# A change to a kernel

A Trainium2 kernel in Tile. Each change is traced through the code before it is run; then its result is given, and at the end why.

## The inputs

From the reference program:

~~~python
kernel_name = 'mk_xattn_seq_d1_seqx_r4_088bf2'
_drawn_inputs = setup_inputs
def setup_inputs(seed: int=0):
    np.random.seed(seed)
    _w = jnp.asarray
    def _rec_inputs():
        import jax
        import jax.numpy as jnp
        _rk = jax.random.key(seed)
        x = -0.000719 + 1.001 * jax.random.normal(jax.random.fold_in(_rk, 1), (8, 112, 320), jnp.float32)
        _lenS = 112 - jax.random.randint(jax.random.fold_in(_rk, 7), (8,), 0, max(1, 112 // 4) + 1, jnp.int32)
        _lenS2 = 375 - jax.random.randint(jax.random.fold_in(_rk, 8), (8,), 0, max(1, 375 // 4) + 1, jnp.int32)
        _ctx_2048P = jax.random.normal(jax.random.fold_in(_rk, 11), (8, 16, 512), jnp.float32)
        _ctx_2048c = jax.random.dirichlet(jax.random.fold_in(_rk, 511), 0.3 * jnp.ones((16,), jnp.float32), (8, 375))
        _ctx_2048t = jnp.einsum('bsk,bkd->bsd', _ctx_2048c, _ctx_2048P)
        _ctx_2048t = _ctx_2048t * jax.lax.rsqrt(jnp.mean(jnp.square(_ctx_2048t)) + 1e-12) * 0.953939
        ctx_2048 = 0.00257118 + 0.99863 * (_ctx_2048t + 0.3 * jax.random.normal(jax.random.fold_in(_rk, 611), (8, 375, 512), jnp.float32))
        fside_S_0 = jax.random.uniform(jax.random.fold_in(_rk, 12), (112,), jnp.float32, 0.0, 0.999706)
        return (x, ctx_2048, fside_S_0)
    x, ctx_2048, fside_S_0 = _rec_inputs()
    def _L0_xattn_setup():
        import jax, jax.numpy as jnp
        import numpy as np
        HEADS = 20
        NUM_TOKENS = 4
        IP_SCALE = 1.0
        SEM_SCALE = 0.5
        RESCALE = 1.0
        EPS = 1e-12
        def _l2norm(x, axis=-1):
            n = jnp.sqrt(jnp.sum(x * x, axis=axis, keepdims=True))
            return x / jnp.maximum(n, EPS)
        key = jax.random.key(seed)
        ks = jax.random.split(key, 10)
        B, S, C = (2, 256, 320)
        T, E = (81, 512)
        inp = {'hidden_states': jax.random.normal(ks[0], (B, S, C), jnp.float32), 'encoder_hidden_states': jax.random.normal(ks[1], (B, T, E), jnp.float32), 'spatial_mask': jax.random.uniform(ks[2], (S,), jnp.float32), 'W_q': jax.random.normal(ks[3], (C, C), jnp.float32) * C ** (-0.5), 'W_k': jax.random.normal(ks[4], (E, C), jnp.float32) * E ** (-0.5), 'W_v': jax.random.normal(ks[5], (E, C), jnp.float32) * E ** (-0.5), 'W_k_ip': jax.random.normal(ks[6], (E, C), jnp.float32) * E ** (-0.5), 'W_v_ip': jax.random.normal(ks[7], (E, C), jnp.float32) * E ** (-0.5), 'W_out': jax.random.normal(ks[8], (C, C), jnp.float32) * C ** (-0.5), 'b_out': jnp.zeros((C,), jnp.float32)}
        return inp
    _L0_xattn_all = _L0_xattn_setup()
    _L0_xattn_in = {k: v for k, v in _L0_xattn_all.items() if k in ('W_q', 'W_k', 'W_v', 'W_k_ip', 'W_v_ip', 'W_out', 'b_out')}
    del _L0_xattn_all
    return {'x': x, 'ctx_2048': ctx_2048, 'fside_S_0': fside_S_0, 'L0_xattn_W_q': _L0_xattn_in['W_q'], 'L0_xattn_W_k': _L0_xattn_in['W_k'], 'L0_xattn_W_v': _L0_xattn_in['W_v'], 'L0_xattn_W_k_ip': _L0_xattn_in['W_k_ip'], 'L0_xattn_W_v_ip': _L0_xattn_in['W_v_ip'], 'L0_xattn_W_out': _L0_xattn_in['W_out'], 'L0_xattn_b_out': _L0_xattn_in['b_out']}
def setup_inputs(seed=0):
    import zlib
    import numpy as np
    out = dict(_drawn_inputs(seed))
    spreads = {'L0_xattn_b_out': (0.0, 0.1)}
    factors = {}
    for name, (base, spread) in spreads.items():
        noise = np.random.default_rng([zlib.crc32(name.encode()), seed]).standard_normal(out[name].shape)
        drawn = base * np.exp(spread * noise) if base else spread * noise
        out[name] = jnp.asarray(drawn.astype(out[name].dtype))
    for name, factor in factors.items():
        out[name] = (out[name] * factor).astype(out[name].dtype)
    return out
~~~

## The kernel

This version passes the check below.

~~~python
from contextlib import ExitStack
import concourse.bass as bass
import concourse.tile as tile
from concourse import mybir
from concourse.masks import make_identity
from concourse._compat import with_exitstack
F32 = mybir.dt.float32
AF = mybir.ActivationFunctionType
ALU = mybir.AluOpType
AX = mybir.AxisListType
HEADS = 20
NIP = 4
SEM_SCALE = 0.5
EPS = 1e-12
@with_exitstack
def kernel_body(
    ctx: ExitStack,
    tc: tile.TileContext,
    x: bass.AP,
    ehs: bass.AP,
    smask: bass.AP,
    w_q: bass.AP,
    w_k: bass.AP,
    w_v: bass.AP,
    w_k_ip: bass.AP,
    w_v_ip: bass.AP,
    w_out: bass.AP,
    b_out: bass.AP,
    out: bass.AP,
):
    nc = tc.nc
    P = 128
    B, S, C = x.shape
    T, E = ehs.shape[1:]
    H = HEADS
    D = C // H
    TT = T - NIP
    NT = (T + P - 1) // P
    TP = NT * P
    NE = E // P
    HC = P // D
    NC = (C + P - 1) // P
    CP = NC * P
    FULL = C // P
    REST = C - FULL * P
    RG = 32
    HN = H * NIP
    VW = NIP + 1 + D
    UW = TT + VW
    UV = UW - D
    SCALE = D ** -0.5
    N = B * NIP
    GROUP = 4
    NG = H // GROUP
    BLK = TP // RG
    QN = P // RG
    WC = [UW - c * P for c in range(NT)]
    GCOL = [sum(WC[:c]) for c in range(NT + 1)]
    GW = GCOL[NT]
    UCOL = QN * GW
    assert (H, D, NC, NT, P) == (20, 16, 3, 3, 128) and RG == 2 * D
    groups = [[i * HC + 2 * a + r for a in range(GROUP)] for i in range(2) for r in range(2)]
    groups.append([2 * HC + a for a in range(GROUP)])
    const = ctx.enter_context(tc.tile_pool(name="const", bufs=1))
    io = ctx.enter_context(tc.tile_pool(name="io", bufs=2))
    work = ctx.enter_context(tc.tile_pool(name="work", bufs=2))
    small = ctx.enter_context(tc.tile_pool(name="small", bufs=3))
    dram = ctx.enter_context(tc.tile_pool(name="dram", bufs=2, space=bass.MemoryType.DRAM))
    ps_qd = ctx.enter_context(tc.tile_pool(name="ps_qd", bufs=4, space=bass.MemoryType.PSUM))
    ps_sc = ctx.enter_context(tc.tile_pool(name="ps_sc", bufs=2, space=bass.MemoryType.PSUM))
    ps_mm = ctx.enter_context(tc.tile_pool(name="ps_mm", bufs=2, space=bass.MemoryType.PSUM))
    def bank(name, spare=False):
        if spare:
            return ps_sc.tile([P, 512], F32, tag="sc", name=name)
        return ps_mm.tile([P, 512], F32, tag="mm", name=name)
    engines = {mybir.EngineType.PE, mybir.EngineType.SP, mybir.EngineType.DVE}
    ctx.enter_context(tc.manual_schedule(engines=engines))
    prologue = ctx.enter_context(ExitStack())
    prologue.enter_context(tc.manual_schedule())
    x_sb = const.tile([S, B, C], F32, tag="x_sb", name="x_sb")
    wq_sb = const.tile([P, NC, CP], F32, tag="wq_sb", name="wq_sb")
    wk_sb = const.tile([P, NE, CP], F32, tag="wk_sb", name="wk_sb")
    wv_sb = const.tile([P, NE, C + REST], F32, tag="wv_sb", name="wv_sb")
    wip = work.tile([P, UCOL], F32, tag="u", name="wip")
    wkip_sb = wip[:, : NE * CP].rearrange("p (e f) -> p e f", f=CP)
    wvip_sb = wip[:, NE * CP : NE * (CP + C)].rearrange("p (e f) -> p e f", f=C)
    wo_sb = const.tile([P, NC, C], F32, tag="wo_sb", name="wo_sb")
    ip_sb = const.tile([N, E], F32, tag="ip_sb", name="ip_sb")
    sm_sb = const.tile([S, 1], F32, tag="sm_sb", name="sm_sb")
    bias_sb = const.tile([S, C], F32, tag="bias_sb", name="bias_sb")
    def load_channels(eng, t, w):
        eng.dma_start(t[:, :FULL, :C], w[: FULL * P, :].rearrange("(i p) f -> p i f", p=P))
        eng.dma_start(t[:REST, FULL, :C], w[FULL * P :, :])
    def load_embed(eng, t, w):
        eng.dma_start(t[:, :, :C], w.rearrange("(e p) f -> p e f", p=P))
    def spread(eng, t):
        v = t[:, :, FULL * P :].rearrange("p k (a r d) -> p k a r d", r=2, d=D)
        for a in (3, 2, 1):
            eng.tensor_copy(v[:, :, a, 0, :], v[:, :, a // 2, a % 2, :])
        eng.memset(v[:, :, :, 1, :], 0.0)
    def load_ctx(b):
        ct = io.tile([P, NT, E], F32, tag="ct", name=f"ct_{b}")
        for c in range(NT):
            rows = min(P, T - c * P)
            some = rows - rows % 16
            nc.sync.dma_start(ct[:some, c, :], ehs[b, c * P : c * P + some, :])
            if some < rows:
                nc.sync.dma_start(ct[some:rows, c, :], ehs[b, c * P + some : c * P + rows, :])
        return ct
    loaded = {0: load_ctx(0)}
    nc.scalar.dma_start(ip_sb, ehs[:, TT:, :])
    wv_in = work.tile([P, BLK, P], F32, tag="xgT", name="wv_in")
    wv_in = wv_in.rearrange("p j k -> p (j k)")[:, : NE * C].rearrange("p (e f) -> p e f", f=C)
    load_embed(nc.sync, wv_in, w_v)
    nc.sync.dma_start(x_sb[:, 0, :], x[0])
    load_channels(nc.sync, wq_sb, w_q)
    load_embed(nc.sync, wk_sb, w_k)
    loaded[1] = load_ctx(1)
    ident = const.tile([P, P], F32, tag="ident", name="ident")
    make_identity(nc, ident)
    nc.gpsimd.memset(wq_sb[REST:, FULL, :], 0.0)
    half = const.tile([P, P], F32, tag="half", name="half")
    nc.gpsimd.memset(half, 1.0)
    for q in range(QN):
        nc.gpsimd.memset(half[q * RG : (q + 1) * RG, q * RG : (q + 1) * RG], 0.5)
    hmask = const.tile([P, HC], F32, tag="hmask", name="hmask")
    nc.vector.tensor_reduce(
        hmask, ident.rearrange("p (h d) -> p h d", d=D), AX.X, ALU.add
    )
    nc.vector.tensor_scalar_mul(hmask, hmask, SCALE)
    emask = const.tile([P, 2], F32, tag="emask", name="emask")
    nc.vector.tensor_reduce(
        emask, hmask.rearrange("p (g r) -> p r g", r=2), AX.X, ALU.add
    )
    ug = const.tile([P, GCOL[NT]], F32, tag="ug", name="ug")
    for c in range(NT):
        nc.gpsimd.memset(ug[:, GCOL[c + 1] - D - 1 : GCOL[c + 1] - D], 1.0)
        nc.gpsimd.memset(ug[:, GCOL[c + 1] - D : GCOL[c + 1]], 0.0)
    NX = 2
    x_ring = []
    for i in range(NX):
        xt = const.tile([P, QN, TP], F32, tag=f"xg_{i}", name=f"xg_{i}")
        nc.gpsimd.memset(xt, 0.0)
        x_ring.append(xt)
    attn_ring = []
    for i in range(2):
        attn_ring.append(const.tile([S, CP], F32, tag=f"attn_{i}", name=f"attn_{i}"))
    k3 = const.tile([P, NT, GROUP, 2, D], F32, tag="k3", name="k3")
    def more_constants():
        nc.gpsimd.memset(k3[:, :, :, 1, :], 0.0)
        nc.gpsimd.memset(wo_sb[REST:, FULL, :], 0.0)
        for at in attn_ring:
            nc.gpsimd.memset(at[:, C:], 0.0)
    ipT = const.tile([P, NE, N], F32, tag="ipT", name="ipT")
    ipnT = const.tile([P, NE, N], F32, tag="ipnT", name="ipnT")
    kipb = const.tile([P, NC, B, HC, NIP], F32, tag="kipb", name="kipb")
    vipd = dram.tile([N, C], F32, tag="vipd", name="vipd", bufs=1)
    def order_values():
        wv_by = wv_sb[:, :, :C].rearrange("p e (a g d) -> p e a g d", g=NG, d=D)
        for i in range(FULL):
            nc.vector.tensor_copy(
                wv_by[:, :, :, 2 * i : 2 * i + 2, :],
                wv_in[:, :, i * P : (i + 1) * P].rearrange("p e (a r d) -> p e a r d", r=2, d=D),
            )
        nc.vector.tensor_copy(
            wv_by[:, :, :, 2 * FULL, :],
            wv_in[:, :, FULL * P :].rearrange("p e (a d) -> p e a d", d=D),
        )
    def normalised_prompts():
        sq = work.tile([N, E], F32, tag="ipn", name="ipsq", bufs=1)
        ss = small.tile([N, 1], F32, tag="ipss", name="ipss", bufs=1)
        nc.vector.tensor_tensor_reduce(
            out=sq, in0=ip_sb, in1=ip_sb, scale=1.0, scalar=0.0, op0=ALU.mult, op1=ALU.add,
            accum_out=ss,
        )
        nc.vector.tensor_scalar_max(ss, ss, EPS * EPS)
        rn = small.tile([N, 1], F32, tag="iprn", name="iprn", bufs=1)
        nc.scalar.activation(rn, ss, AF.Sqrt)
        nc.vector.reciprocal(rn, rn)
        ipn = work.tile([N, E], F32, tag="ipn", name="ipn", bufs=1)
        nc.vector.tensor_scalar(ipn, ip_sb, rn, 0.5, op0=ALU.mult, op1=ALU.mult)
        yield
        for src, dst, n in ((ipn, ipnT, "n"), (ip_sb, ipT, "r")):
            ps = bank(f"ps_ipT{n}")
            for e in range(NE):
                nc.tensor.transpose(
                    ps[:, e * N : (e + 1) * N], src[:, e * P : (e + 1) * P], ident[:N, :N]
                )
            nc.vector.tensor_copy(
                dst, ps[:, : NE * N].rearrange("p (e n) -> p e n", n=N)
            )
        yield
    def prompt_projections():
        spread(nc.gpsimd, wkip_sb)
        for i in range(NC):
            ps = bank(f"ps_kip{i}")
            for e in range(NE):
                nc.tensor.matmul(
                    ps[:, :N],
                    wkip_sb[:, e, i * P : (i + 1) * P],
                    ipT[:, e, :],
                    start=(e == 0),
                    stop=(e == NE - 1),
                )
            kip = work.tile([P, N], F32, tag="kip", name=f"kip_{i}")
            nc.scalar.copy(kip, ps[:, :N])
            nc.vector.tensor_tensor(
                kipb[:, i],
                kip.rearrange("p (b n) -> p b n", n=NIP).unsqueeze(2).to_broadcast([P, B, HC, NIP]),
                hmask.unsqueeze(1).unsqueeze(3).to_broadcast([P, B, HC, NIP]),
                ALU.mult,
            )
            yield
        ps = bank("ps_vip")
        for e in range(NE):
            nc.tensor.matmul(
                ps[:N, :C], ipT[:, e, :], wvip_sb[:, e, :], start=(e == 0), stop=(e == NE - 1)
            )
        vip = work.tile([N, C], F32, tag="vip", name="vip", bufs=1)
        nc.scalar.copy(vip, ps[:N, :C])
        yield
        nc.sync.dma_start(vipd, vip)
        yield
    queries = {}
    pairs = [[0]] + [list(range(b, min(b + 2, B))) for b in range(1, B, 2)]
    def project_queries(bs):
        n = len(bs)
        xT = work.tile([P, NC, 2 * S], F32, tag="xT", name=f"xT_{bs[0]}", bufs=1)
        qT = work.tile([P, NC, 2 * S], F32, tag="qT", name=f"qT_{bs[0]}", bufs=2)
        qm = work.tile([P, NC, 2, 2 * S], F32, tag="qm", name=f"qm_{bs[0]}", bufs=2)
        for j, b in enumerate(bs):
            queries[b] = (qT, qm, j)
        nc.gpsimd.memset(xT[REST:, FULL, :], 0.0)
        for i in range(NC):
            cn = min(P, C - i * P)
            if bs[0] == 0:
                ps = ps_qd.tile([P, 512], F32, tag="qd", name=f"ps_x_0_{i}")
            else:
                ps = bank(f"ps_x_{bs[0]}_{i}", spare=bs[0] > 1 and i > 0)
            for j, b in enumerate(bs):
                nc.tensor.transpose(
                    ps[:cn, j * S : (j + 1) * S], x_sb[:, b, i * P : i * P + cn], ident[:S, :S]
                )
            nc.scalar.copy(xT[:cn, i, : n * S], ps[:cn, : n * S])
            yield
        for i in range(NC):
            ps = bank(f"ps_q_{bs[0]}_{i}")
            for j in range(NC):
                nc.tensor.matmul(
                    ps[:, : n * S],
                    wq_sb[:, j, i * P : (i + 1) * P],
                    xT[:, j, : n * S],
                    start=(j == 0),
                    stop=(j == NC - 1),
                )
            for r in range(2 if i < FULL else 1):
                nc.vector.tensor_scalar_mul(
                    qm[:, i, r, : n * S], ps[:, : n * S], emask[:, r : r + 1]
                )
            nc.scalar.copy(qT[:, i, : n * S], ps[:, : n * S])
            yield
    st = {}
    def load_next(b):
        if 2 <= b < B:
            loaded[b] = load_ctx(b)
    def begin(b):
        s = st[b] = dict(ct=loaded.pop(b))
        s["ctxT"] = work.tile([P, NE, TP], F32, tag="ctxT", name=f"ctxT_{b}")
        nc.gpsimd.memset(s["ctxT"][:, :, T:], 0.0)
        s["kT"] = work.tile([P, NC, TT], F32, tag="kT", name=f"kT_{b}")
        s["vext"] = work.tile([P, NT, C + REST], F32, tag="vext", name=f"vext_{b}", bufs=1)
        s["k3"] = k3
        s["vd"] = dram.tile([TP, C], F32, tag="vd", name=f"vd_{b}")
        s["u"] = work.tile([P, UCOL], F32, tag="u", name=f"u_{b}")
        s["vr"] = work.tile([P, BLK, NG, D], F32, tag="vr", name=f"vr_{b}")
        s["ipl"] = work.tile([S, H, NIP], F32, tag="ipl", name=f"ipl_{b}")
        s["ss"] = work.tile([S, H], F32, tag="ss", name=f"ss_{b}")
        s["pvs"] = work.tile([S, H, VW], F32, tag="pvs", name=f"pvs_{b}")
        s["vip"] = work.tile([S, NIP, H, D], F32, tag="vipb", name=f"vip_{b}")
    def region(b, c):
        u = st[b]["u"].rearrange("p (q w) -> p q w", w=GW)
        return u[:, :, GCOL[c] : GCOL[c + 1]]
    def transposed_context(b):
        begin(b)
        s = st[b]
        ct, ctxT = s["ct"], s["ctxT"]
        for c in range(NT):
            rows = min(P, TT - c * P)
            ps = bank(f"ps_c_{b}_{c}", spare=b > 1 and c > 0)
            for e in range(NE):
                nc.tensor.transpose(
                    ps[:, e * P : e * P + rows],
                    ct[:rows, c, e * P : (e + 1) * P],
                    ident[:rows, :rows],
                )
            o = ctxT[:, :, c * P : c * P + rows]
            i = ps.rearrange("p (e t) -> p e t", t=P)[:, :, :rows]
            if c % 2 and b < 1:
                nc.vector.tensor_copy(o, i)
            else:
                nc.scalar.copy(o, i)
            yield
    def awake(n, end=False):
        if end:
            ps = ps_qd.tile([P, 512], F32, tag="qd", name=f"ps_w_{n}")
        else:
            ps = bank(f"ps_w_{n}", spare=True)
        for _ in range(n):
            nc.tensor.matmul(ps[:, :P], ident, ident, start=True, stop=True)
    def first_gram():
        ctxT = st[0]["ctxT"]
        banks = []
        for c in range(NT):
            banks.append(ps_qd.tile([P, 512], F32, tag="qd", name=f"ps_g_0_{c}"))
            if c == NT - 1:
                nc.gpsimd.tensor_copy(ctxT[:, :, TT:T], ipnT[:, :, :NIP])
            c0, c1 = c * P, min(c * P + P, T)
            for r in range(c + 1):
                for e in range(NE):
                    nc.tensor.matmul(
                        banks[r][:, c0 - r * P : c1 - r * P],
                        ctxT[:, e, r * P : (r + 1) * P],
                        ctxT[:, e, c0:c1],
                        start=(e == 0),
                        stop=(e == NE - 1),
                    )
                if c == NT - 1:
                    doubled(banks[r], r)
                yield
    def doubled(ps, c):
        t0 = c * P
        k = min(P, TT - t0)
        g = ug[:, GCOL[c] : GCOL[c] + T - t0]
        nc.scalar.mul(g, ps[:, : T - t0], 2.0)
        nc.gpsimd.tensor_tensor(g[:, :k], g[:, :k], half[:, :k], ALU.mult)
    def gram(b):
        ctxT = st[b]["ctxT"]
        nc.gpsimd.tensor_copy(ctxT[:, :, TT:T], ipnT[:, :, b * NIP : (b + 1) * NIP])
        for c in range(NT):
            t0 = c * P
            ps = bank(f"ps_g_{b}_{c}")
            for e in range(NE):
                nc.tensor.matmul(
                    ps[:, : T - t0],
                    ctxT[:, e, t0 : t0 + P],
                    ctxT[:, e, t0:T],
                    start=(e == 0),
                    stop=(e == NE - 1),
                )
            doubled(ps, c)
            yield
    def gram_to_groups(b, blocks):
        for q in blocks:
            for a in range(GROUP):
                nc.sync.dma_start(
                    st[b]["u"][a * RG : (a + 1) * RG, q * GW : (q + 1) * GW],
                    ug[q * RG : (q + 1) * RG, :],
                )
    def keys(b):
        s = st[b]
        for i in range(NC):
            ps = bank(f"ps_k_{b}_{i}")
            if 0 < b < B - 1 and i == FULL:
                for c in range(NT):
                    rows = min(P, TT - c * P)
                    nc.tensor.transpose(
                        ps[:, c * P : c * P + rows],
                        s["k3"][:rows, c].rearrange("p a r d -> p (a r d)"),
                        ident[:rows, :rows],
                    )
                nc.scalar.copy(s["kT"][:, i, :], ps[:, :TT])
                yield
                return
            for e in range(NE):
                nc.tensor.matmul(
                    ps[:, :TT],
                    wk_sb[:, e, i * P : (i + 1) * P],
                    s["ctxT"][:, e, :TT],
                    start=(e == 0),
                    stop=(e == NE - 1),
                )
            nc.scalar.copy(s["kT"][:, i, :], ps[:, :TT])
            yield
    def values(b):
        s = st[b]
        ctxT, vext = s["ctxT"], s["vext"]
        w = C + REST if 0 < b < B - 1 else C
        for c in range(NT):
            ps = bank(f"ps_v_{b}_{c}")
            for e in range(NE):
                nc.tensor.matmul(
                    ps[:, :w],
                    ctxT[:, e, c * P : (c + 1) * P],
                    wv_sb[:, e, :w],
                    start=(e == 0),
                    stop=(e == NE - 1),
                )
            nc.scalar.copy(vext[:, c, :w], ps[:, :w])
            if w > C and c == NT - 1:
                nc.gpsimd.tensor_copy(
                    s["k3"][:, :, :, 0, :],
                    vext[:, :, C:].rearrange("p c (a d) -> p c a d", d=D),
                )
            yield
    def values_to_dram(b, eng, c0=0, c1=NT):
        eng.dma_start(
            st[b]["vd"][c0 * P : c1 * P].rearrange("(c p) x -> p c x", p=P),
            st[b]["vext"][:, c0:c1, :C],
        )
    def values_to_groups(b):
        s = st[b]
        w = NG * D
        for a in range(GROUP):
            nc.sync.dma_start(
                s["vr"][a * RG : (a + 1) * RG].rearrange("p j g d -> p j (g d)"),
                s["vd"][:, a * w : (a + 1) * w].rearrange("(j i) x -> i j x", i=RG),
            )
    def prompt_values(b):
        nc.sync.dma_start(
            st[b]["vip"].rearrange("p n h d -> p (n h d)"),
            vipd[b * NIP : (b + 1) * NIP, :].rearrange("n c -> (n c)").partition_broadcast(S),
        )
    def placed(b, g):
        s = st[b]
        for c in range(NT):
            nc.gpsimd.tensor_copy(
                region(b, c)[:, :, UV - c * P :], s["vr"][:, c * QN : (c + 1) * QN, g, :]
            )
    def prompt_logits(b):
        s = st[b]
        qT, _, j = queries[b]
        ps = bank(f"ps_ip_{b}", spare=b == B - 1)
        for i in range(NC):
            heads = slice(0, HC, 1) if i < FULL else slice(0, HC, 2)
            hn = min(HC, H - i * HC)
            nc.tensor.matmul(
                ps[:S, i * HC * NIP : (i * HC + hn) * NIP],
                qT[:, i, j * S : (j + 1) * S],
                kipb[:, i, b, heads, :],
                start=True,
                stop=True,
            )
        nc.scalar.copy(s["ipl"], ps[:S, :HN].rearrange("p (h n) -> p h n", n=NIP))
        yield
    def scores(b, g, a, early=False):
        s = st[b]
        _, qm, j = queries[b]
        i, r = g // 2, g % 2
        if early and (g + a // 2) % 2:
            ps = ps_qd.tile([P, 512], F32, tag="qd", name=f"ps_s_{b}_{g}_{a}")
        elif b == B - 1 and g > 1 and a < 2:
            ps = bank(f"ps_s_{b}_{g}_{a}")
        else:
            ps = ps_sc.tile([P, 512], F32, tag="sc", name=f"ps_s_{b}_{g}_{a}")
        nc.tensor.matmul(
            ps[:S, :TT],
            qm[a * RG : (a + 1) * RG, i, r, j * S : (j + 1) * S],
            s["kT"][a * RG : (a + 1) * RG, i, :],
            start=True,
            stop=True,
        )
        s["sc", g, a] = ps
    def probabilities(b, g, a):
        s = st[b]
        ps = s.pop(("sc", g, a))
        nmx = small.tile([S, 1], F32, tag="nmx", name=f"nmx_{b}_{g}_{a}", bufs=4)
        nc.vector.tensor_reduce(nmx, ps[:S, :TT], AX.X, ALU.max, negate=True)
        if ("p", g) not in s:
            s["p", g] = work.tile([S, GROUP, TT], F32, tag="p", name=f"p_{b}_{g}", bufs=3)
        p = s["p", g][:, a, :]
        nc.scalar.activation(p, ps[:S, :TT], AF.Exp, bias=nmx)
        xg = x_ring[(b * NG + g) % NX]
        nc.sync.dma_start(
            xg[a * RG : a * RG + S // QN, :, :TT], p
        )
    def transposed(b, g):
        xg = x_ring[(b * NG + g) % NX]
        xT = work.tile([P, BLK, P], F32, tag="xgT", name=f"xgT_{b}_{g}")
        nc.vector.transpose(
            xT.rearrange("p j (k q) -> p q j k", q=QN),
            xg.rearrange("p q (j k) -> p q j k", k=RG),
        )
        st[b]["xT", g] = xT
    def multiplied(b, g):
        s = st[b]
        xT = s.pop(("xT", g))
        banks = []
        for a in range(GROUP):
            if b == B - 1 and (g, a // 2) in ((NG - 2, 0), (NG - 1, 1)):
                banks.append(bank(f"ps_qd_{b}_{g}_{a}"))
            else:
                banks.append(ps_qd.tile([P, 512], F32, tag="qd", name=f"ps_qd_{b}_{g}_{a}"))
        for j in range(BLK):
            c, q = j // QN, j % QN
            for a in range(GROUP):
                nc.tensor.matmul(
                    banks[a][:S, j * RG : UW],
                    xT[a * RG : (a + 1) * RG, j, :S],
                    region(b, c)[a * RG : (a + 1) * RG, q, q * RG :],
                    start=(j == 0),
                    stop=(j == BLK - 1),
                )
            yield
        s["qd", g] = banks
    def value_sums(b, g):
        s = st[b]
        for h, ps in zip(groups[g], s["qd", g]):
            nc.scalar.copy(s["pvs"][:, h, :], ps[:S, TT:UW])
    def shared(b, g):
        s = st[b]
        some = list(enumerate(zip(groups[g], s["qd", g])))[:2]
        if b == B - 1:
            t = work.tile([P, NE, TP], F32, tag="ctxT", name=f"shared_{b}_{g}")
            prods = [t[:S, a, :TT] for a, _ in some]
        else:
            t = work.tile([S, NIP, H, D], F32, tag="wv", name=f"shared_{b}_{g}", bufs=1)
            prods = [t.rearrange("p n h d -> p (n h d)")[:, a * TP : a * TP + TT] for a, _ in some]
        p = s["p", g]
        for a, (h, ps) in some:
            nc.scalar.copy(prods[a], ps[:S, :TT])
        yield
        for a, _ in some:
            nc.gpsimd.tensor_tensor(prods[a], prods[a], p[:, a, :], ALU.mult)
        yield
        for a, (h, _) in some:
            nc.scalar.activation(prods[a], prods[a], AF.Copy, accum_out=s["ss"][:, h : h + 1])
        yield
    def reduced(b, g, a0=0):
        s = st[b]
        for a, (h, ps) in list(enumerate(zip(groups[g], s.pop(("qd", g)))))[a0:]:
            junk = small.tile([S, TT], F32, tag="junk", name=f"junk_{b}_{h}", bufs=1)
            nc.vector.tensor_tensor_reduce(
                out=junk,
                in0=ps[:S, :TT],
                in1=s["p", g][:, a, :],
                scale=1.0,
                scalar=0.0,
                op0=ALU.mult,
                op1=ALU.add,
                accum_out=s["ss"][:, h : h + 1],
            )
        del s["p", g]
    def finish(b, heads=(0, H), eng=None, late=False, table=None):
        s = st[b]
        eng = eng or nc.gpsimd
        h0, h1 = heads
        n = h1 - h0
        part = slice(h0, h1)
        def sm(name):
            return small.tile([S, H], F32, tag=name, name=f"{name}_{b}_{h0}", bufs=1)[:, :n]
        def sm4(name):
            return small.tile([S, H, NIP], F32, tag=name, name=f"{name}_{b}_{h0}", bufs=1)[:, :n]
        def over_ip(t):
            return t.unsqueeze(2).to_broadcast([S, n, NIP])
        pvs = s["pvs"][:, part]
        if not late:
            if b == B - 1:
                s["xb"] = work.tile([P, NE, TP], F32, tag="ctxT", name=f"xb_{b}")[:S, 0, :C]
            else:
                s["xb"] = work.tile([S, C], F32, tag="xb", name=f"xb_{b}", bufs=1)
            nc.gpsimd.tensor_tensor(s["xb"], x_sb[:, b, :], bias_sb, ALU.add)
        z = pvs[:, :, NIP]
        z2 = sm("z2")
        nc.vector.scalar_tensor_tensor(z2, z, EPS * EPS, z, ALU.mult, ALU.mult)
        rn = sm("rn")
        nc.vector.tensor_tensor(rn, s["ss"][:, part], z2, ALU.max)
        yield
        nc.scalar.activation(rn, rn, AF.Sqrt)
        nc.scalar.preload_act_table(AF.Exp)
        zr = sm("zr")
        nc.vector.reciprocal(zr, z)
        attn = attn_ring[b % 2]
        ah = attn[:, :C].rearrange("p (h d) -> p h d", d=D)[:, part]
        eng.tensor_tensor(
            ah, pvs[:, :, NIP + 1 :], zr.unsqueeze(2).to_broadcast([S, n, D]), ALU.mult
        )
        yield
        nc.vector.reciprocal(rn, rn)
        fu = sm4("fu")
        nc.vector.tensor_tensor(fu, pvs[:, :, :NIP], over_ip(rn), ALU.mult)
        nc.vector.scalar_tensor_tensor(fu, fu, SEM_SCALE, s["ipl"][:, part], ALU.mult, ALU.add)
        mx = sm("mx")
        nc.vector.tensor_reduce(mx, fu, AX.X, ALU.max)
        nc.vector.tensor_tensor(fu, fu, over_ip(mx), ALU.subtract)
        yield
        ex = sm4("ex")
        nc.scalar.activation(ex, fu, AF.Exp)
        if table:
            nc.scalar.preload_act_table(table)
        yield
        sx = sm("sx")
        nc.vector.tensor_reduce(sx, ex, AX.X, ALU.add)
        rx = sm("rx")
        nc.vector.reciprocal(rx, sx)
        w = sm4("w")
        nc.vector.scalar_tensor_tensor(w, ex, sm_sb, over_ip(rx), ALU.mult, ALU.mult)
        yield
        wv = work.tile([S, NIP, H, D], F32, tag="wv", name=f"wv_{b}_{h0}", bufs=1)[:, :, :n]
        eng.tensor_tensor(
            wv,
            s["vip"][:, :, part],
            w.rearrange("p h n -> p n h").unsqueeze(3).to_broadcast([S, NIP, n, D]),
            ALU.mult,
        )
        if late:
            ips = small.tile([S, GROUP, D], F32, tag="ips", name=f"ips_{b}", bufs=1)
            nc.vector.tensor_reduce(ips, wv.rearrange("p n h d -> p h d n"), AX.X, ALU.add)
            nc.vector.tensor_tensor(ah, ah, ips, ALU.add)
        else:
            eng.tensor_tensor(wv[:, :2], wv[:, :2], wv[:, 2:], ALU.add)
            eng.tensor_tensor(ah, ah, wv[:, 0], ALU.add)
            eng.tensor_tensor(ah, ah, wv[:, 1], ALU.add)
        yield
        i0, i1 = h0 * D // P, -(-h1 * D // P)
        ps = bank(f"ps_a_{b}_{h0}", spare=True)
        for i in range(i0, i1):
            nc.tensor.transpose(
                ps[:, i * S : (i + 1) * S], attn[:, i * P : (i + 1) * P], ident[:S, :S]
            )
        aT = work.tile([P, NC, S], F32, tag="aT", name=f"aT_{b}_{h0}")
        nc.scalar.copy(
            aT[:, i0:i1], ps[:, i0 * S : i1 * S].rearrange("p (i s) -> p i s", s=S)
        )
        yield
        if not late:
            s["o"] = bank(f"ps_o_{b}", spare=b >= B - 2)
        ps = s["o"]
        for i in range(i0, i1):
            nc.tensor.matmul(
                ps[:S, :C], aT[:, i, :], wo_sb[:, i, :], start=(i == 0), stop=(i == NC - 1)
            )
        if h1 < H:
            yield
            return
        yield
        ob = work.tile([S, C], F32, tag="ob", name=f"ob_{b}", bufs=1)
        nc.vector.tensor_tensor(ob, ps[:S, :C], s["xb"], ALU.add)
        yield
        nc.sync.dma_start(out[b], ob)
        del st[b]
        yield
    def drain(*gens):
        for gen in gens:
            for _ in gen:
                pass
    LEAD = 2
    steps = [(b, g) for b in range(B) for g in range(NG)]
    gens = {}
    def run(key, make, pieces=1):
        if key not in gens:
            gens[key] = make()
        for _ in range(pieces):
            next(gens[key], None)
    def between(b, g):
        nb = b + 1
        new = nb < B
        first = [bs for bs in pairs if bs[0] == (nb if b == 0 else nb + 1)]
        rest = [bs for bs in pairs if bs[0] == nb]
        if g == 0:
            if new:
                run(("g", nb), lambda: gram(nb), 3)
            if b == 0:
                run(("pp",), prompt_projections, NC + 1)
            if b > 0 and new:
                run(("f", b - 1), lambda: finish(b - 1))
        if g == 1:
            if new:
                run(("v", nb), lambda: values(nb), 2)
            for bs in first if b == 0 else ():
                run(("q", bs[0]), lambda: project_queries(bs), 3)
        if g == 2 and new:
            run(("v", nb), None)
            run(("k", nb), lambda: keys(nb))
            for bs in first if b == 0 else ():
                run(("q", bs[0]), None)
        if g == 2 and b > 0 and new:
            run(("f", b - 1), None, 2)
        if g == 3:
            if new:
                run(("k", nb), None, 1)
            for bs in first if b > 0 else ():
                run(("q", bs[0]), lambda: project_queries(bs), 3)
            run(("t", b), lambda: prompt_logits(b))
            if nb < B - 1:
                run(("k", nb), None, 1)
            if b > 0 and new:
                run(("f", b - 1), None)
            for bs in rest:
                run(("q", bs[0]), None)
        if g == 4:
            if nb + 1 < B:
                run(("c", nb + 1), lambda: transposed_context(nb + 1))
            if b > 0 and new:
                run(("f", b - 1), None, 2)
            if nb + 1 < B:
                run(("c", nb + 1), None, 2)
            for bs in (first if b > 0 else []) + rest:
                run(("q", bs[0]), None)
    prompts = normalised_prompts()
    context = transposed_context(0)
    products = first_gram()
    next(prompts)
    awake(4)
    next(context)
    awake(3)
    next(context)
    next(products)
    next(prompts)
    next(context)
    order_values()
    drain(products)
    gram_to_groups(0, range(QN))
    run(("v", 0), lambda: values(0))
    run(("q", 0), lambda: project_queries(pairs[0]), 3)
    run(("v", 0), None, 2)
    values_to_dram(0, nc.scalar)
    spread(nc.gpsimd, wq_sb)
    nc.gpsimd.tensor_copy(wv_sb[:, :, C:], wk_sb[:, :, FULL * P : C])
    spread(nc.gpsimd, wk_sb)
    run(("q", 0), None)
    run(("k", 0), lambda: keys(0))
    run(("q", 0), None)
    for a in range(GROUP):
        scores(0, 0, a, early=True)
        probabilities(0, 0, a)
    run(("q", 0), None)
    values_to_groups(0)
    for a in range(GROUP):
        scores(0, 1, a, early=True)
        probabilities(0, 1, a)
    load_embed(nc.sync, wkip_sb, w_k_ip)
    load_embed(nc.sync, wvip_sb, w_v_ip)
    nc.sync.dma_start(x_sb[:, 1:5, :], x[1:5].rearrange("b s c -> s b c"))
    load_channels(nc.sync, wo_sb, w_out)
    nc.sync.dma_start(sm_sb, smask.unsqueeze(1))
    nc.sync.dma_start(bias_sb, b_out.partition_broadcast(S))
    nc.sync.dma_start(x_sb[:, 5:, :], x[5:].rearrange("b s c -> s b c"))
    transposed(0, 0)
    placed(0, 0)
    run(("k", 0), None, 2)
    drain(transposed_context(1))
    more_constants()
    prologue.close()
    ctx.enter_context(tc.manual_schedule(engines=engines | {mybir.EngineType.Activation}))
    for n, (b, g) in enumerate(steps[:-NG]):
        coming = steps[n + LEAD]
        for j, _ in enumerate(multiplied(b, g)):
            for a in {0: (2, 3), 6: (0, 1)}.get(j, ()):
                scores(*coming, a)
                if j == 0:
                    probabilities(*coming, a)
            if j == 2:
                transposed(*steps[n + 1])
                if 1 <= g <= 3:
                    gram_to_groups(b + 1, {1: (0,), 2: (2,), 3: (3,)}[g])
                if g in (1, 2) and b > 0:
                    run(("f", b - 1), None)
        value_sums(b, g)
        if g == 2 and b > 0:
            run(("f", b - 1), None)
        for a in (0, 1):
            probabilities(*coming, a)
        if n == len(steps) - NG - 1:
            sums = shared(b, g)
            next(sums)
            reduced(b, g, 2)
        else:
            reduced(b, g)
        placed(*steps[n + 1])
        if g == 0 and b > 1:
            run(("f", b - 2), None)
        if g == 0:
            load_next(b + 2)
        elif g == 1:
            gram_to_groups(b + 1, (1,))
        elif g == 3:
            values_to_groups(b + 1)
        if g == 1 and b == 0:
            run(("pp",), None)
        if g == NG - 1:
            prompt_values(b)
        between(b, g)
        if g == 1:
            values_to_dram(b + 1, nc.sync, 0, 2)
        if g == 2:
            values_to_dram(b + 1, nc.sync, 2)
    ctx.enter_context(
        tc.manual_schedule(
            engines=engines | {mybir.EngineType.Activation, mybir.EngineType.Pool}
        )
    )
    next(sums)
    b = B - 1
    before = ("f", b - 1)
    for g in range(NG):
        coming = g + LEAD if g + LEAD < NG else None
        for j, _ in enumerate(multiplied(b, g)):
            for a in {0: (2, 3), 1: (0, 1)}.get(j, ()) if coming else ():
                scores(b, coming, a)
                probabilities(b, coming, a)
            if j != 2:
                continue
            drain(sums)
            if g == 2:
                run(before, lambda: finish(b - 1))
            if g == 3:
                nc.scalar.preload_act_table(AF.Sqrt)
            if g + 1 < NG:
                transposed(b, g + 1)
            if g == 2:
                run(before, None)
            if g == 3:
                run(before, None)
        value_sums(b, g)
        if g < LEAD + 1:
            sums = shared(b, g)
            next(sums)
            reduced(b, g, 2)
        else:
            reduced(b, g)
        if g + 1 < NG:
            placed(b, g + 1)
        if g < LEAD + 1:
            next(sums)
        if g == 0:
            run(("k", b), None)
            run(("f", b - 2), None)
        if g == 1:
            prompt_values(b)
        if g == 2:
            run(before, None, 2)
        between(b, g)
        if g == 3:
            run(before, None)
            first = finish(b, (0, FULL * HC), table=AF.Sqrt)
            for _ in range(6):
                next(first)
    last = finish(b, (FULL * HC, H), nc.vector, late=True)
    run(before, None, 2)
    awake(11, end=True)
    for _ in range(3):
        next(last)
    run(before, None)
    next(first)
    next(last)
    next(first)
    run(before, None)
    drain(first)
    drain(last)
_INS = [
    "x",
    "ctx_2048",
    "fside_S_0",
    "L0_xattn_W_q",
    "L0_xattn_W_k",
    "L0_xattn_W_v",
    "L0_xattn_W_k_ip",
    "L0_xattn_W_v_ip",
    "L0_xattn_W_out",
    "L0_xattn_b_out",
]
_OUTS = [((8, 112, 320), "float32")]
def kernel(**inputs):
    import numpy as _np
    import concourse.bacc as _bacc
    import concourse.tile as _tile
    from concourse import mybir as _mybir
    from concourse.bass_utils import run_bass_kernel_spmd as _run
    nc = _bacc.Bacc("TRN2", target_bir_lowering=False, num_devices=1)
    arrays, args = {}, []
    for name in _INS:
        a = _np.ascontiguousarray(inputs[name])
        arrays[f"in_{name}_dram"] = a
        args.append(
            nc.dram_tensor(
                f"in_{name}_dram", a.shape, _mybir.dt.from_np(a.dtype), kind="ExternalInput"
            ).ap()
        )
    for i, (shape, dtype) in enumerate(_OUTS):
        dt = _mybir.dt.from_np(_np.dtype(dtype))
        args.append(nc.dram_tensor(f"out_{i}_dram", shape, dt, kind="ExternalOutput").ap())
    with _tile.TileContext(nc) as tc:
        kernel_body(tc, *args)
    r = _run(nc, [arrays], core_ids=[0])
    got = tuple(r.results[0][f"out_{i}_dram"] for i in range(len(_OUTS)))
    return got[0]
~~~

## The check

Each version is built for the chip and then run in the instruction-level simulator with its race detector on. The run must end, and the outputs must be finite and agree with the reference within bounds. A version can fail by a data race, a semaphore race, a deadlock, NaN or inf, wrong values, a read of memory that it has not written, or a refusal by the build. The simulator fills memory that was never written with NaN and refuses most reads of bytes that still belong to an earlier tile. Tile gives a tile its slot at its first write; tiles of one tag take their slots in the order in which the code first writes them, while other ready work may be reordered; a deadlock over slots is found when the kernel is built.

## Change 1, to the kernel above

~~~diff
--- before.py
+++ after.py
@@ -155,6 +155,7 @@
     ipnT = const.tile([P, NE, N], F32, tag="ipnT", name="ipnT")
     kipb = const.tile([P, NC, B, HC, NIP], F32, tag="kipb", name="kipb")
     vipd = dram.tile([N, C], F32, tag="vipd", name="vipd", bufs=1)
+    vipx = dram.tile([2, H, NIP, C], F32, tag="vipx", name="vipx", bufs=1)
     def order_values():
         wv_by = wv_sb[:, :, :C].rearrange("p e (a g d) -> p e a g d", g=NG, d=D)
         for i in range(FULL):
@@ -360,7 +361,7 @@
         s = st[b]
         for i in range(NC):
             ps = bank(f"ps_k_{b}_{i}")
-            if 0 < b < B - 1 and i == FULL:
+            if b > 0 and i == FULL:
                 for c in range(NT):
                     rows = min(P, TT - c * P)
                     nc.tensor.transpose(
@@ -384,7 +385,7 @@
     def values(b):
         s = st[b]
         ctxT, vext = s["ctxT"], s["vext"]
-        w = C + REST if 0 < b < B - 1 else C
+        w = C + REST if b > 0 else C
         for c in range(NT):
             ps = bank(f"ps_v_{b}_{c}")
             for e in range(NE):
@@ -420,6 +421,30 @@
             st[b]["vip"].rearrange("p n h d -> p (n h d)"),
             vipd[b * NIP : (b + 1) * NIP, :].rearrange("n c -> (n c)").partition_broadcast(S),
         )
+    def prompt_values_by_head():
+        nc.sync.dma_start(
+            vipx,
+            vipd[N - 2 * NIP :, :]
+            .rearrange("(b n) c -> b n c", n=NIP)
+            .unsqueeze(1)
+            .to_broadcast([2, H, NIP, C]),
+        )
+    def load_prompt_values_by_head():
+        bd = io.tile([P, NT, E], F32, tag="ct", name="bd")[:HN, :2, :C]
+        nc.sync.dma_start(bd, vipx.rearrange("b h n c -> (h n) b c"))
+        return bd
+    def own_channels(bd):
+        v = bd.rearrange("p b (h d) -> p b h d", d=D)
+        for sign, base in ((1, 0), (-1, NIP - 1)):
+            nc.gpsimd.affine_select(
+                out=v,
+                in_=v,
+                compare_op=ALU.is_ge,
+                fill=0.0,
+                base=base,
+                pattern=[[0, 2], [-sign * NIP, H], [0, D]],
+                channel_multiplier=sign,
+            )
     def placed(b, g):
         s = st[b]
         for c in range(NT):
@@ -429,7 +454,7 @@
     def prompt_logits(b):
         s = st[b]
         qT, _, j = queries[b]
-        ps = bank(f"ps_ip_{b}", spare=b == B - 1)
+        ps = bank(f"ps_ip_{b}")
         for i in range(NC):
             heads = slice(0, HC, 1) if i < FULL else slice(0, HC, 2)
             hn = min(HC, H - i * HC)
@@ -442,15 +467,13 @@
             )
         nc.scalar.copy(s["ipl"], ps[:S, :HN].rearrange("p (h n) -> p h n", n=NIP))
         yield
-    def scores(b, g, a, early=False):
+    def scores(b, g, a, early=False, ps=None):
         s = st[b]
         _, qm, j = queries[b]
         i, r = g // 2, g % 2
         if early and (g + a // 2) % 2:
             ps = ps_qd.tile([P, 512], F32, tag="qd", name=f"ps_s_{b}_{g}_{a}")
-        elif b == B - 1 and g > 1 and a < 2:
-            ps = bank(f"ps_s_{b}_{g}_{a}")
-        else:
+        elif ps is None:
             ps = ps_sc.tile([P, 512], F32, tag="sc", name=f"ps_s_{b}_{g}_{a}")
         nc.tensor.matmul(
             ps[:S, :TT],
@@ -486,8 +509,8 @@
         xT = s.pop(("xT", g))
         banks = []
         for a in range(GROUP):
-            if b == B - 1 and (g, a // 2) in ((NG - 2, 0), (NG - 1, 1)):
-                banks.append(bank(f"ps_qd_{b}_{g}_{a}"))
+            if b == B - 1 and (g, a // 2) in ((1, 0), (2, 1), (3, 1), (4, 1)):
+                banks.append(bank(f"ps_qd_{b}_{g}_{a}", spare=g == 3))
             else:
                 banks.append(ps_qd.tile([P, 512], F32, tag="qd", name=f"ps_qd_{b}_{g}_{a}"))
         for j in range(BLK):
@@ -502,21 +525,19 @@
                 )
             yield
         s["qd", g] = banks
-    def value_sums(b, g):
-        s = st[b]
-        for h, ps in zip(groups[g], s["qd", g]):
+    def value_sums(b, g, a0=0):
+        s = st[b]
+        for h, ps in list(zip(groups[g], s["qd", g]))[a0:]:
             nc.scalar.copy(s["pvs"][:, h, :], ps[:S, TT:UW])
     def shared(b, g):
         s = st[b]
         some = list(enumerate(zip(groups[g], s["qd", g])))[:2]
-        if b == B - 1:
-            t = work.tile([P, NE, TP], F32, tag="ctxT", name=f"shared_{b}_{g}")
-            prods = [t[:S, a, :TT] for a, _ in some]
-        else:
-            t = work.tile([S, NIP, H, D], F32, tag="wv", name=f"shared_{b}_{g}", bufs=1)
-            prods = [t.rearrange("p n h d -> p (n h d)")[:, a * TP : a * TP + TT] for a, _ in some]
+        t = work.tile([P, NE, TP], F32, tag="ctxT", name=f"shared_{b}_{g}")
+        prods = [t[:S, a, :TT] for a, _ in some]
         p = s["p", g]
         for a, (h, ps) in some:
+            if b == B - 1:
+                nc.scalar.copy(s["pvs"][:, h, :], ps[:S, TT:UW])
             nc.scalar.copy(prods[a], ps[:S, :TT])
         yield
         for a, _ in some:
@@ -540,7 +561,7 @@
                 accum_out=s["ss"][:, h : h + 1],
             )
         del s["p", g]
-    def finish(b, heads=(0, H), eng=None, late=False, table=None):
+    def finish(b, heads=(0, H), eng=None, late=False, bd=None):
         s = st[b]
         eng = eng or nc.gpsimd
         h0, h1 = heads
@@ -585,8 +606,6 @@
         yield
         ex = sm4("ex")
         nc.scalar.activation(ex, fu, AF.Exp)
-        if table:
-            nc.scalar.preload_act_table(table)
         yield
         sx = sm("sx")
         nc.vector.tensor_reduce(sx, ex, AX.X, ALU.add)
@@ -595,6 +614,55 @@
         w = sm4("w")
         nc.vector.scalar_tensor_tensor(w, ex, sm_sb, over_ip(rx), ALU.mult, ALU.mult)
         yield
+        i0, i1 = h0 * D // P, -(-h1 * D // P)
+        if bd is not None:
+            ps = ps_qd.tile([P, 512], F32, tag="qd", name=f"ps_wT_{b}")
+            nc.tensor.transpose(
+                ps[: n * NIP, :S], w.rearrange("s h n -> s (h n)"), ident[:S, :S]
+            )
+            wT = work.tile([P, NE, TP], F32, tag="ctxT", name=f"wT_{b}")[:, 0, :S]
+            nc.scalar.copy(wT[: n * NIP], ps[: n * NIP, :S])
+            yield
+            ps = bank(f"ps_a_{b}_{h0}")
+            for i in range(i0, i1):
+                r0, r1 = i * RG, min((i + 1) * RG, n * NIP)
+                cn = (r1 - r0) // NIP * D
+                o = ps[:, i * S : (i + 1) * S]
+                nc.tensor.matmul(
+                    o, attn[:, i * P : (i + 1) * P], ident[:S, :S], start=True, stop=False
+                )
+                nc.tensor.matmul(
+                    o[:cn],
+                    bd[r0:r1, i * P : i * P + cn],
+                    wT[r0:r1],
+                    start=False,
+                    stop=True,
+                )
+            aT = work.tile([P, NC, S], F32, tag="aT", name=f"aT_{b}_{h0}")
+            nc.scalar.copy(
+                aT[:, i0:i1], ps[:, i0 * S : i1 * S].rearrange("p (i s) -> p i s", s=S)
+            )
+            yield
+            s["o"] = bank(f"ps_o_{b}", spare=True)
+            for i in range(i0, i1):
+                nc.tensor.matmul(
+                    s["o"][:S, :C], aT[:, i, :], wo_sb[:, i, :], start=(i == 0), stop=(i == NC - 1)
+                )
+            if h1 < H:
+                yield
+                return
+            yield
+        else:
+            yield from prompt_sums_and_projection(
+                b, s, eng, part, n, h0, h1, i0, i1, w, attn, ah, late
+            )
+        ob = work.tile([S, C], F32, tag="ob", name=f"ob_{b}", bufs=1)
+        nc.vector.tensor_tensor(ob, s["o"][:S, :C], s["xb"], ALU.add)
+        yield
+        nc.sync.dma_start(out[b], ob)
+        del st[b]
+        yield
+    def prompt_sums_and_projection(b, s, eng, part, n, h0, h1, i0, i1, w, attn, ah, late):
         wv = work.tile([S, NIP, H, D], F32, tag="wv", name=f"wv_{b}_{h0}", bufs=1)[:, :, :n]
         eng.tensor_tensor(
             wv,
@@ -611,7 +679,6 @@
             eng.tensor_tensor(ah, ah, wv[:, 0], ALU.add)
             eng.tensor_tensor(ah, ah, wv[:, 1], ALU.add)
         yield
-        i0, i1 = h0 * D // P, -(-h1 * D // P)
         ps = bank(f"ps_a_{b}_{h0}", spare=True)
         for i in range(i0, i1):
             nc.tensor.transpose(
@@ -623,21 +690,12 @@
         )
         yield
         if not late:
-            s["o"] = bank(f"ps_o_{b}", spare=b >= B - 2)
+            s["o"] = bank(f"ps_o_{b}")
         ps = s["o"]
         for i in range(i0, i1):
             nc.tensor.matmul(
                 ps[:S, :C], aT[:, i, :], wo_sb[:, i, :], start=(i == 0), stop=(i == NC - 1)
             )
-        if h1 < H:
-            yield
-            return
-        yield
-        ob = work.tile([S, C], F32, tag="ob", name=f"ob_{b}", bufs=1)
-        nc.vector.tensor_tensor(ob, ps[:S, :C], s["xb"], ALU.add)
-        yield
-        nc.sync.dma_start(out[b], ob)
-        del st[b]
         yield
     def drain(*gens):
         for gen in gens:
@@ -680,8 +738,9 @@
                 run(("k", nb), None, 1)
             for bs in first if b > 0 else ():
                 run(("q", bs[0]), lambda: project_queries(bs), 3)
-            run(("t", b), lambda: prompt_logits(b))
-            if nb < B - 1:
+            if new:
+                run(("t", b), lambda: prompt_logits(b))
+            if new:
                 run(("k", nb), None, 1)
             if b > 0 and new:
                 run(("f", b - 1), None)
@@ -696,6 +755,8 @@
                 run(("c", nb + 1), None, 2)
             for bs in (first if b > 0 else []) + rest:
                 run(("q", bs[0]), None)
+            if nb == B - 1:
+                run(("t", nb), lambda: prompt_logits(nb))
     prompts = normalised_prompts()
     context = transposed_context(0)
     products = first_gram()
@@ -777,7 +838,11 @@
             values_to_groups(b + 1)
         if g == 1 and b == 0:
             run(("pp",), None)
-        if g == NG - 1:
+        if (b, g) == (B - 3, 1):
+            prompt_values_by_head()
+        if (b, g) == (B - 2, 1):
+            bd = load_prompt_values_by_head()
+        if g == NG - 1 and b < B - 2:
             prompt_values(b)
         between(b, g)
         if g == 1:
@@ -792,58 +857,73 @@
     next(sums)
     b = B - 1
     before = ("f", b - 1)
+    places = {0: {0: (2, 3), 1: (0, 1)}, 1: {0: (2, 3), 2: (0, 1)}, 2: {0: (2, 3), 2: (0, 1)}}
     for g in range(NG):
-        coming = g + LEAD if g + LEAD < NG else None
+        own = {}
+        for a in (0, 1) if g in places else ():
+            if g == 0:
+                own[a] = bank(f"ps_s_{b}_{g + LEAD}_{a}")
+            elif g == 2:
+                own[a] = ps_qd.tile([P, 512], F32, tag="qd", name=f"ps_s_{b}_{g + LEAD}_{a}")
         for j, _ in enumerate(multiplied(b, g)):
-            for a in {0: (2, 3), 1: (0, 1)}.get(j, ()) if coming else ():
-                scores(b, coming, a)
-                probabilities(b, coming, a)
+            for a in places.get(g, {}).get(j, ()):
+                if g == 1 and a < 2:
+                    own[a] = ps_qd.tile([P, 512], F32, tag="qd", name=f"ps_s_{b}_{g + LEAD}_{a}")
+                scores(b, g + LEAD, a, ps=own.get(a))
+                probabilities(b, g + LEAD, a)
             if j != 2:
                 continue
             drain(sums)
             if g == 2:
-                run(before, lambda: finish(b - 1))
-            if g == 3:
-                nc.scalar.preload_act_table(AF.Sqrt)
+                run(before, lambda: finish(b - 1, bd=bd[:, 0]))
             if g + 1 < NG:
                 transposed(b, g + 1)
-            if g == 2:
-                run(before, None)
             if g == 3:
-                run(before, None)
-        value_sums(b, g)
-        if g < LEAD + 1:
+                run(before, None, 2)
+                nc.scalar.preload_act_table(AF.Sqrt)
+        if g <= LEAD:
             sums = shared(b, g)
             next(sums)
+            value_sums(b, g, 2)
             reduced(b, g, 2)
         else:
+            value_sums(b, g)
+            if g == NG - 1:
+                run(before, None)
+                next(first)
+                run(before, None)
+                nc.scalar.preload_act_table(AF.Sqrt)
+                run(before, None)
             reduced(b, g)
         if g + 1 < NG:
             placed(b, g + 1)
-        if g < LEAD + 1:
+        if g <= LEAD:
             next(sums)
         if g == 0:
-            run(("k", b), None)
             run(("f", b - 2), None)
         if g == 1:
             prompt_values(b)
+            own_channels(bd)
         if g == 2:
-            run(before, None, 2)
-        between(b, g)
+            run(before, None)
         if g == 3:
+            first = finish(b, (0, FULL * HC), bd=bd[:, 1])
+            next(first)
+            next(first)
             run(before, None)
-            first = finish(b, (0, FULL * HC), table=AF.Sqrt)
-            for _ in range(6):
-                next(first)
+            next(first)
     last = finish(b, (FULL * HC, H), nc.vector, late=True)
-    run(before, None, 2)
-    awake(11, end=True)
-    for _ in range(3):
-        next(last)
-    run(before, None)
+    next(last)
     next(first)
     next(last)
+    awake(3, end=True)
     next(first)
+    for _ in range(2):
+        next(last)
+    for _ in range(2):
+        next(first)
+    for _ in range(4):
+        next(last)
     run(before, None)
     drain(first)
     drain(last)
~~~

### Trace

1. Hunks in order.
 - `vipx`, a DRAM tile [2, 20, 4, 320], bufs=1.
 - `keys` and `values`: the k3 route now also covers b=7.
 - New `prompt_values_by_head`, `load_prompt_values_by_head` (tag "ct") and `own_channels` (Pool).
 - `prompt_logits` always uses tag "mm"; `scores` accepts a bank.
 - `multiplied`: new choice of mm, sc or qd banks at b=7.
 - `value_sums` gets `a0`; `shared` always uses tag "ctxT" and copies the pvs of two heads at b=7.
 - `finish`: a `bd` branch with `ps_wT`, `wT` and accumulating matmuls; the old tail up to the projection moves to `prompt_sums_and_projection`.
 - `between`: `prompt_logits(7)` moves to (6,4), and the third `keys(7)` piece to (6,3).
 - Main loop: calls for vipx and bd; `prompt_values` only for b<6.
 - Last batch: new interleaving of `before`, `first` and `last`.

2. Who writes vipx and bd? `vipd` is written by the pp piece at (0,1). At (5,1) rows 24..31 go to vipx, broadcast over 20 heads. At (6,1) bd reads "(h n) b c", shape [80, 2, 320]. Its "ct" slot: ct_6 is consumed by `transposed_context(6)` at (4,4), and ct_7 at (5,4), so a slot is free. Row 4h+n holds prompt n, and index 0 is batch 6. This closes.

3. Mask: the first select keeps p-4h>=0, the second -p+4h+3>=0. Head h keeps rows 4h..4h+3. Pool works in SBUF only, which is legal for it.

4. Accumulation in `ps_a`. For i=0 the `attn` matmul (K=112, start=True) writes 128x112, then `bd[0:32]` with `wT[0:32]` adds. For i=1 the rows are 32..64; for i=2 they are 64..80, with cn=64. The Trainium skill's PSUM page says that start clears the bits of the whole bank but not the data; each group is finished before the next start, so nothing is lost. Do two row tiles write one bank together? Between rows 0..31 and rows 32..63 stands a K=112 matmul that covers both row groups, and matmuls complete in program order (the skill's TensorE page). No pair of separate row tiles is adjacent.

5. Keys and values at b=7: `values(7)` ends at (6,2) and fills k3. `keys(7)` has three pieces: one at (6,2), two at (6,3). Scores (7,0) are issued during (6,3) for i=0, which needs piece 0 only, as do scores (7,1) in (6,4). Scores (7,4) need i=2, complete by then. `queries[7]`: six pieces, three at (5,3), then one each at (5,4), (6,3), (6,4); `prompt_logits(7)` comes after the sixth.

6. PSUM slots at b=7. g=0: four qd, own scores in mm. g=1: mm for a=0,1, two qd, then two qd for scores at j=2. g=2: two qd plus two mm, with scores in two qd. g=3: two qd plus two sc. g=4: two qd plus two mm. Each predecessor has been read by then. At g=4 `ps_a_6` (mm) waits for `reduced(7,4)`, a DVE reader issued later. Can that cycle? Segments 6 to 8 of batch 6 put nothing on DVE, so DVE reaches `reduced`. `ps_a_7_16` (sc) waits for `ps_o_6`, read by the DVE add of `ob_6`; nothing on DVE before that add depends on `ps_a_7_16`. No cycle.

7. SBUF slots. "ctxT": `shared_7_2` is drained at g=3, j=2; `xb_7` then holds one slot to the end, and `wT_6` and `wT_7` use the other in turn, slots coming from the free pool. Tags with bufs=1: `rn_6` is last read in segment 3, before `first` segment 1; `w_6` in segment 6, before `first` segment 5; `w_7_0` in segment 6, before `last` segment 5. These close.

8. Does every generator run to its end? Segments of `finish(6, bd=...)`, by yields: 1 rn; 2 sqrt and ah; 3 fu; 4 ex; 5 w; 6 wT; 7 aT; 8 projection; 9 `ob` add; 10 `nc.sync.dma_start(out[b], ob)`. The store sits after the ninth yield, so ten advances are needed.

9. Count of advances of `before` = ("f", 6):
 - g=2, j=2: `run(before, lambda: ...)`, 1.
 - g=2 tail: `run(before, None)`, 2.
 - g=3, j=2: `run(before, None, 2)`, 4.
 - g=3 tail: one, 5.
 - g=4 tail: three `run(before, None)`, 8.
 - after the loop: one `run(before, None)`, 9.
 Is there a tenth? The closing `drain` calls take only `first` and `last`. `between` is not called for b=7, and `between(6, g)` drives ("f", 5). The line `run(("f", b - 2), None)` at b=7, g=0 drives ("f", 5).

10. Cross-check of the count on ("f", 5): (6,0) one, (6,1) one, (6,2) one at j=2, one after `value_sums` and two in `between`, (6,3) one, (6,4) two, (7,0) one: ten, the store being the last. The old tail for batch 6 gave 1+1+2+1+1+2+1+1 = 10. The new one gives nine. The suspicion holds: `ob_6` is computed but `out[6]` is never stored.

11. The other two: `first` gets 3+1+1+1+2 = 8, then drain; `last` gets 1+1+2+4 = 8, then drain reaches its store. `out[7]` is written, and `out[0]` to `out[5]` too.

12. Weighing: the slots and the new arithmetic close. One fault is certain on every schedule: the 112x320 block `out[6]` has no writer. No kernel instruction reads it, so the run should end, and the never-written output should come back as the NaN fill, failing the finiteness test. If the output buffer started as zeros instead, the failure would show as wrong values; the stated fill favours NaN.

Verdict before the run: it produces NaN or inf (chance of passing: 4 in 100).

### Result

The version failed with a data race.

~~~text
PsumBankConflict: PSUM bank conflict (core 0): PE WRITE(ps_a_6_0_5457) and the earlier PE WRITE(ps_a_6_0_5457) both use PSUM bank 6, partitions 0-31, and nothing orders them: the earlier instruction is PE instruction #2632 and engine PE is only synchronized with PE instructions through #2630. PSUM collision: two Tensor Engine matmuls from different row tiles (stationary operands at SBUF partitions 0 and 32, tiling mode 32x128) write the same PSUM bank quadrant (partitions 0-127 and 0-127) without ordering. The PE array runs different row tiles of one tiling mode concurrently; on trn2 this is NRT error 1004 (PSUM_COLLISION) at 4 or more fp32 columns per matmul and silently wrong sums at 1-2 columns.
Prior Instruction I-5459 :  PE Matmult wait:S[Activation_49]>=496 out=[dt.float32@ps_a_6_0_5457_set:[[512, 128], [1, 112]]] in=[dt.float32@wT_6_5453_set:[[1536, 32], [1, 112]], dt.float32@bd_4592_set:[[1536, 32], [1, 128]]] start_tensor_calc=False stop_tensor_calc=True tile_size=(32, 128) tile_position=(0, 0) 
Current Instruction I-5461 :  PE Matmult out=[dt.float32@ps_a_6_0_5457_set+112:[[512, 128], [1, 112]]] in=[dt.float32@wT_6_5453_set+49152:[[1536, 32], [1, 112]], dt.float32@bd_4592_set+49280:[[1536, 32], [1, 128]]] start_tensor_calc=False stop_tensor_calc=True tile_size=(32, 128) tile_position=(32, 0) 
~~~

## Trying a fix

In `ps_a_6_0`, I-5459 (PE #2632) adds `bd[0:32]` by `wT[0:32]` at tile position (0, 0). I-5461 adds rows 32 to 64 at (32, 0), into the same bank, 112 columns on. Both are in mode 32x128, and PE is synchronized only through #2630. The lines `r0, r1 = i * RG, ...` with `bd[r0:r1, ...]` choose a new row tile for each `i`. The K=112 matmul between them supplies no wait, contrary to step 4. A repair can keep one row tile per bank. `own_channels` zeroes every foreign head's row, so all `n * NIP` rows from partition 0 give the same sum; this needs no extra bank or wait. `ps_a_7_0` shares these lines. Steps 8 to 10 hold as well: `before` gets nine advances, and the store of `out[6]` needs a tenth.

~~~diff
--- before.py
+++ after.py
@@ -626,6 +626,5 @@
             ps = bank(f"ps_a_{b}_{h0}")
             for i in range(i0, i1):
-                r0, r1 = i * RG, min((i + 1) * RG, n * NIP)
-                cn = (r1 - r0) // NIP * D
+                cn = min(P, C - i * P)
                 o = ps[:, i * S : (i + 1) * S]
                 nc.tensor.matmul(
@@ -634,6 +633,6 @@
                 nc.tensor.matmul(
                     o[:cn],
-                    bd[r0:r1, i * P : i * P + cn],
-                    wT[r0:r1],
+                    bd[: n * NIP, i * P : i * P + cn],
+                    wT[: n * NIP],
                     start=False,
                     stop=True,
@@ -925,5 +924,5 @@
     for _ in range(4):
         next(last)
-    run(before, None)
+    run(before, None, 2)
     drain(first)
     drain(last)
~~~

Batch 6 now contracts 80 rows and batch 7 contracts 64, always from partition 0, so no two row tiles of one mode meet in a bank. The added products are exact zeros over written, finite rows. The tenth advance emits the store of `out[6]`. The slots stay as they were. What remains is a fault later than the one reported, such as the 64-partition add at `i` = 2 closing a 128-partition group, or wrong values in the mask; both look sound, so a pass is likely. Chance of passing: 83 in 100.

The patched version stopped with an error in the simulator.

~~~text
RuntimeError: Attempt to read from psum tensor ps_a_6_0_5457 but that data is in the middle of an accumulation group. 
~~~

### A second try, on top of the first

The first fault is gone: the bank conflict no longer stops the run. It hid another, which the first patch kept. The message says that `ps_a_6_0` was read inside an accumulation group. For `i` = 0 and 1 both matmuls cover 128 output partitions. For `i` = 2 the `attn` matmul starts all 128 with `stop=False`, while the `bd` matmul with `stop=True` writes only `o[:cn]`, and `cn` is 320 - 256 = 64. Partitions 64 to 127 are never closed, yet the copy into `aT[:, i0:i1]` reads them. A repair can close those partitions too. Widening `bd` to `CP` = 384 channels, with zeros from `C` on, lets the closing matmul cover the same 128; narrowing the group instead would also change the copy and the projection.

~~~diff
--- before.py
+++ after.py
@@ -431,9 +431,10 @@
         )
     def load_prompt_values_by_head():
-        bd = io.tile([P, NT, E], F32, tag="ct", name="bd")[:HN, :2, :C]
-        nc.sync.dma_start(bd, vipx.rearrange("b h n c -> (h n) b c"))
+        bd = io.tile([P, NT, E], F32, tag="ct", name="bd")[:HN, :2, :CP]
+        nc.sync.dma_start(bd[:, :, :C], vipx.rearrange("b h n c -> (h n) b c"))
         return bd
     def own_channels(bd):
-        v = bd.rearrange("p b (h d) -> p b h d", d=D)
+        nc.gpsimd.memset(bd[:, :, C:], 0.0)
+        v = bd[:, :, :C].rearrange("p b (h d) -> p b h d", d=D)
         for sign, base in ((1, 0), (-1, NIP - 1)):
             nc.gpsimd.affine_select(
@@ -626,5 +627,4 @@
             ps = bank(f"ps_a_{b}_{h0}")
             for i in range(i0, i1):
-                cn = min(P, C - i * P)
                 o = ps[:, i * S : (i + 1) * S]
                 nc.tensor.matmul(
@@ -632,6 +632,6 @@
                 )
                 nc.tensor.matmul(
-                    o[:cn],
-                    bd[: n * NIP, i * P : i * P + cn],
+                    o,
+                    bd[: n * NIP, i * P : (i + 1) * P],
                     wT[: n * NIP],
                     start=False,
~~~

Each column block now starts and stops over the same 128 partitions, so the copy reads only closed groups. The 64 added channels are written zeros and fit the 512-wide "ct" row; the DMA still fills 320 channels and stays the tile's first write. `ps_a_7_0` only uses channels below 256. The new `memset` is Pool work ahead of the masks, with no new slot. A later fault, in batch 7's tail or the values, could still show, but the recount found none. Chance of passing: 86 in 100.

The patched version passed the check.

The run confirms that no reported conflict or open group remains and that all outputs, `out[6]` included, agree; it was not run on a chip. One base for all rows cures the collision; closing the group meets a simulator rule and adds zeros only. Given up are the short 32-row contractions. The tenth advance was never tested alone, nor was the mask. No further place shows the slip.

## Why change 1 failed

The rule is in the message, and the Trainium skill's PSUM page has the same hazard: different row tiles of one tiling mode must not write one bank and quadrant unordered, even at disjoint columns. Before the change `ps_a` took only transposes from partition 0. The second rule is the simulator's: a read may not touch PSUM elements of an accumulation group that a matmul has opened and that no `stop=True` matmul has closed.

On a chip the kind of collision named is real (error 1004 at 4 or more columns; here 112). Whether it survives the full-height matmul in between is not run.

The trace in hindsight. Step 4 went wrong twice. It asked the right question, then closed it with "No pair of separate row tiles is adjacent", resting on in-order completion. The PSUM page instead asks software to synchronize different row tiles on one bank, and the code showed `bd[r0:r1, ...]` at bases 0, 32 and 64 into one `bank(f"ps_a_{b}_{h0}")`, with no wait between them. It also noted "cn=64" for i=2 and still called each group finished, though the `attn` matmul had opened 128 partitions.

Steps 8 to 10 recount correctly: `("f", 6)` gets nine advances and its store needs ten. The reported conflict stopped the run first, so the effect of the missing store is not run. The patched version supplies the tenth with `run(before, None, 2)`. Step 12 therefore ranked an end-of-run symptom above two faults met earlier.

To carry over. When a change slices a matmul's contraction rows at 32-partition bases and sends the products to one PSUM bank, treat each pair of different row tiles of one tiling mode that write the same quadrant of it as a conflict unless a wait or an explicit drain orders them; a full-height matmul between them does not satisfy this check. Also compare the output partitions of the matmul that starts a group with those of the one that stops it.
